# A change to a kernel

A Trainium2 kernel in raw Bass for eight cores. Each change is traced through the code before it is run; then its result is given, and at the end why.

## The inputs

From the reference program:

~~~python
kernel_name = 'mk_seq_postln_d1_jaxref_1024_aa1f2e'
def setup_inputs(seed: int = 0):
    np.random.seed(seed)
    _w = jnp.asarray
    def _L0_attn_setup():
        import jax, jax.numpy as jnp
        import numpy as np
        B, T, D = (8, 2048, 1024)
        K_SIZE = 1024
        key = jax.random.key(seed)
        ks = jax.random.split(key, 4)
        s = 0.02
        return {'minibatch': jax.random.normal(ks[0], (B, T, D), dtype=jnp.float32), 'Wq': jax.random.normal(ks[1], (D, K_SIZE), dtype=jnp.float32) * s, 'bq': jnp.zeros((K_SIZE,), dtype=jnp.float32), 'Wk': jax.random.normal(ks[2], (D, K_SIZE), dtype=jnp.float32) * s, 'bk': jnp.zeros((K_SIZE,), dtype=jnp.float32), 'Wv': jax.random.normal(ks[3], (D, D), dtype=jnp.float32) * s, 'bv': jnp.zeros((D,), dtype=jnp.float32)}
    _L0_attn_in = _L0_attn_setup()
    def _L0_ffn_setup():
        import jax, jax.numpy as jnp
        import numpy as np
        D_MODEL = 1024
        M = 64
        INNER = 16
        key = jax.random.key(seed)
        ks = jax.random.split(key, 9)
        def init(k, shape, fan_in):
            bound = 1.0 / np.sqrt(fan_in)
            return jax.random.uniform(k, shape, jnp.float32, -bound, bound)
        x = jax.random.normal(ks[0], (16, 4096, D_MODEL), dtype=jnp.float32)
        Win = init(ks[1], (D_MODEL, M), D_MODEL)
        bin_ = init(ks[2], (M,), D_MODEL)
        W1 = init(ks[3], (M, INNER), 1)
        b1 = init(ks[4], (M, INNER), 1)
        W2 = init(ks[5], (M, INNER), INNER)
        b2 = init(ks[6], (M,), INNER)
        Wout = init(ks[7], (M, D_MODEL), M)
        bout = init(ks[8], (D_MODEL,), M)
        return {'x': x, 'Win': Win, 'bin_': bin_, 'W1': W1, 'b1': b1, 'W2': W2, 'b2': b2, 'Wout': Wout, 'bout': bout}
    _L0_ffn_in = _L0_ffn_setup()
    _d = {
        "L0_attn_minibatch": _L0_attn_in["minibatch"],
        "L0_attn_Wq": _L0_attn_in["Wq"],
        "L0_attn_bq": _L0_attn_in["bq"],
        "L0_attn_Wk": _L0_attn_in["Wk"],
        "L0_attn_bk": _L0_attn_in["bk"],
        "L0_attn_Wv": _L0_attn_in["Wv"],
        "L0_attn_bv": _L0_attn_in["bv"],
        "L0_ffn_Win": _L0_ffn_in["Win"],
        "L0_ffn_bin_": _L0_ffn_in["bin_"],
        "L0_ffn_W1": _L0_ffn_in["W1"],
        "L0_ffn_b1": _L0_ffn_in["b1"],
        "L0_ffn_W2": _L0_ffn_in["W2"],
        "L0_ffn_b2": _L0_ffn_in["b2"],
        "L0_ffn_Wout": _L0_ffn_in["Wout"],
        "L0_ffn_bout": _L0_ffn_in["bout"],
    }
    _x0 = _d["L0_attn_minibatch"]
    _d["L0_attn_minibatch"] = jax.random.normal(jax.random.fold_in(jax.random.key(seed), 1), (8, 2048, 1024), dtype=_x0.dtype)
    del _x0
    return _d
~~~

## The kernel

This version passes the check below. Parts that the changes do not touch are left out, as marked.

~~~python
import numpy as np
import concourse.bass as bass
import concourse.mybir as mybir
from concourse.bass_utils import run_bass_kernel_spmd
from contextlib import ExitStack
F32 = mybir.dt.float32
BF16 = mybir.dt.bfloat16
AF = mybir.ActivationFunctionType
ALU = mybir.AluOpType
AX = mybir.AxisListType
T, D = 2048, 1024
NT, NDC = 16, 8
M, INNER = 64, 16
NXS = 8
VS = D + M
CW = [T - 128 * jc for jc in range(NT)]
COFF = [sum(CW[:jc]) for jc in range(NT)]
PTOT = sum(CW)
NCH = [2 if w > 1024 else 1 for w in CW]
CH0 = [sum(NCH[:jc]) for jc in range(NT)]
LATE = 12
NRA = 5
BANK6, BANK7 = 6 * 512, 7 * 512
def chunk(jc, c):
    return COFF[jc] + 1024 * c, min(1024, CW[jc] - 1024 * c)
# ... lines 26 to 47 left out
SLOT = big_slots()
BASE = [0, 1024, 2048]
def build_nc(debug=False):
    nc = bass.Bass("TRN2", target_bir_lowering=False)
    def din(name, shape):
        return nc.dram_tensor(name, shape, F32, kind="ExternalInput").ap()
    x_h = din("x", [T, D])
    xt_h = din("xt", [4, NDC, 128, 512])
    wqT_h = din("wqT", [D, D])
    wkT_h = din("wkT", [D, D])
    wv_h = din("wv", [D, D])
    wvT_h = din("wvT", [D, D])
    bq_h = din("bqT", [128, 8])
    bk_h = din("bkT", [128, 8])
    bv_h = din("bvT", [128, 8])
    bvr_h = din("bvr", [1, D])
    win_h = din("win", [D, M])
    bin_h = din("bin2", [128, 1])
    w1c_h = din("w1c", [128, 8])
    b1c_h = din("b1c", [128, 8])
    w2d_h = din("w2d", [128, 8 * M])
    b2c_h = din("b2c", [M, 1])
    wout_h = din("wout", [M, D])
    boutr_h = din("boutr", [1, D])
    mask_h = din("mask", [128, 128])
    ident_h = din("ident", [128, 128])
    z_h = nc.dram_tensor("z", [T, D], F32, kind="ExternalOutput").ap()
    left, right, sems = ExitStack(), ExitStack(), ExitStack()
    def sbl(name, shape, dtype):
        return left.enter_context(nc.sbuf_tensor(name + "_sb", shape, dtype, side="left"))
    def sem(name):
        return sems.enter_context(nc.semaphore(name))
    ps = left.enter_context(nc.psum_tensor("ps", [128, 4096], F32))
    xT = sbl("xT", [128, NDC * T], BF16)
    Kp = sbl("Kp", [128, NDC * T], BF16)
    V = sbl("V", [128, NT * VS], BF16)
    P = sbl("P", [128, PTOT], BF16)
    B = sbl("B", [128, NDC * D], BF16)
    bvb = sbl("bvb", [128, D], BF16)
    mask = sbl("mask", [128, 128], BF16)
    ident = sbl("ident", [128, 128], BF16)
    onesm = sbl("onesm", [128, 128], BF16)
    winc = sbl("winc", [128, NDC * M], BF16)
    winc2 = sbl("winc2", [128, NDC * M], BF16)
    WU = sbl("WU", [128, NDC * 65], BF16)
    w2d = sbl("w2d", [128, 8 * M], BF16)
# ... lines 94 to 96 left out
    b1x = sbl("b1x", [128, 8], F32)
    bin2 = sbl("bin2", [128, 1], F32)
    b2c = sbl("b2c", [M, 1], F32)
    b2x = sbl("b2x", [M, 1], F32)
    nb1 = sbl("nb1", [128, 8], F32)
    b1h = sbl("b1h", [128, 8], BF16)
    bq = sbl("bq", [128, 8], BF16)
    bk = sbl("bk", [128, 8], BF16)
    bv = sbl("bv", [128, 8], BF16)
    bvw = sbl("bvw", [128, M], F32)
    w_s = sbl("w_s", [128, 8], F32)
    qk_s = sbl("qk_s", [128, 1], F32)
    c_s = sbl("c_s", [128, 16], F32)
    eps = sbl("eps", [128, 1], F32)
    nm0 = sbl("nm0", [128, 16], F32)
# ... lines 112 to 127 left out
    wv = r1.enter_context(nc.sbuf_tensor("wv_sb", [128, NDC * D], BF16, side="right"))
    wkT = r1.enter_context(nc.sbuf_tensor("wkT_sb", [128, NDC * D], BF16, side="right"))
    wqT = r1.enter_context(nc.sbuf_tensor("wqT_sb", [128, NDC * D], BF16, side="right"))
    wvf = Kp[:, :].bitcast(F32)
    x0f = P[:, 0:8192].bitcast(F32)
    wvT = P[:, 8192:16384]
    bvrep = P[:, 16384:17408]
    bkrep = Kp[:, 0:D]
    winf = B[:, 0:2 * NDC * M].bitcast(F32)
    bvrf = B[M:M + 1, 2048:4096].bitcast(F32)
    bvrh = B[M:M + 1, 4096:5120]
    sWv = [sem(f"sWv{k}") for k in range(8)]
    sX0 = [sem(f"sX0_{k}") for k in range(8)]
    sX1 = [sem(f"sX1_{k}") for k in range(4)]
    sX2, sX3, sBv, sWvT = sem("sX2"), sem("sX3"), sem("sBv"), sem("sWvT")
    sWk = [sem(f"sWk{k}") for k in range(8)]
    sWq = [sem(f"sWq{k}") for k in range(8)]
    sCst, sFfn, sFb, sWin, sZst = sem("sCst"), sem("sFfn"), sem("sFb"), sem("sWin"), sem("sZst")
    sXs = [sem(f"sXs{k}") for k in range(NXS)]
    pV, pCs, pB, pW, pU, pK, pVw = (sem("pV"), sem("pCs"), sem("pB"), sem("pW"), sem("pU"),
                                    sem("pK"), sem("pVw"))
    pS, pSp, pR, pT, pG, pO = sem("pS"), sem("pSp"), sem("pR"), sem("pT"), sem("pG"), sem("pO")
    vX0, vV, vRep, vWc, vWu, vU, vVw, vSet, vOne = (
        sem("vX0"), sem("vV"), sem("vRep"), sem("vWc"), sem("vWu"), sem("vU"), sem("vVw"),
        sem("vSet"), sem("vOne"))
    vB1, vH, pB2 = sem("vB1"), sem("vH"), sem("pB2")
    vMax, vMin, vEb, vSum, vRc, vR0, vSc = (sem("vMax"), sem("vMin"), sem("vEb"), sem("vSum"),
                                            sem("vRc"), sem("vR0"), sem("vSc"))
    vY, vNm, vS, vG, vZp, vNm2, vZ = (sem("vY"), sem("vNm"), sem("vS"), sem("vG"), sem("vZp"),
                                      sem("vNm2"), sem("vZ"))
    aWv, aB, aK, aEx, aF0, aSq, aLn, aRs, aH, aSq2, aLn2, aRs2 = (
        sem("aWv"), sem("aB"), sem("aK"), sem("aEx"), sem("aF0"), sem("aSq"), sem("aLn"),
        sem("aRs"), sem("aH"), sem("aSq2"), sem("aLn2"), sem("aRs2"))
    pRh, pOh, vBn, vMv = sem("pRh"), sem("pOh"), sem("vBn"), sem("vMv")
    vRh, vZh = sem("vRh"), sem("vZh")
    vBr, pBv, aBv = sem("vBr"), sem("pBv"), sem("aBv")
    emptied = {}
    def pair(k):
        return ps[:, k * 1024:(k + 1) * 1024]
    csum = ps[:, BANK6:BANK6 + 64]
    bvwp = ps[:, BANK6 + 64:BANK6 + 128]
    wp, up, qkp = BANK6 + 128, BANK6 + 136, BANK6 + 144
    VWP = (1024, 1024 + 512, BANK6 + 256)
    BP = (3, 2, 0, 1, 2, 0, 1, 2)
    KP = (0, 1, 2, 0)
    VWT = ((0, 7), (7, 7), (14, 2))
    with nc.Block() as block:
        xT3 = xT[:, :].rearrange("p (c t) -> p c t", c=NDC)
        xt4 = xt_h.rearrange("b c p t -> b p c t")
        V3 = V[:, :].rearrange("p (t v) -> p t v", t=NT)
        WU3 = WU[:, :].rearrange("p (c m) -> p c m", c=NDC)
        @block.gpsimd
        def _(g):
            g.wait_ge(sX0[5], 16)
            for k in range(4):
                g.dma_start(out=xT3[:, 2 * k:2 * k + 2, 512:1024],
                            in_=xt4[1, :, 2 * k:2 * k + 2, :]).then_inc(sX1[k], 16)
            g.dma_start(out=xT3[:, :, 1024:1536], in_=xt4[2, :, :, :]).then_inc(sX2, 16)
            g.dma_start(out=xT3[:, :, 1536:2048], in_=xt4[3, :, :, :]).then_inc(sX3, 16)
            g.dma_start(out=bq[:, :], in_=bq_h).then_inc(sCst, 16)
            g.dma_start(out=bk[:, :], in_=bk_h).then_inc(sCst, 16)
            g.dma_start(out=bv[:, :], in_=bv_h).then_inc(sCst, 16)
            for kc in range(NDC):
                g.dma_start(out=wkT[:, kc * D:(kc + 1) * D],
                            in_=wkT_h[kc * 128:(kc + 1) * 128, :]).then_inc(sWk[kc], 16)
                g.dma_start(out=wqT[:, kc * D:(kc + 1) * D],
                            in_=wqT_h[kc * 128:(kc + 1) * 128, :]).then_inc(sWq[kc], 16)
            g.dma_start(out=wvT.rearrange("p (c o) -> p c o", c=NDC),
                        in_=wvT_h.rearrange("(c p) o -> p c o", p=128)).then_inc(sWvT, 16)
            g.dma_start(out=mask[:, :], in_=mask_h).then_inc(sFfn, 16)
            g.dma_start(out=ident[:, :], in_=ident_h).then_inc(sFfn, 16)
            g.dma_start(out=w2d[:, :], in_=w2d_h).then_inc(sFfn, 16)
            g.dma_start(out=wout[0:M, :], in_=wout_h).then_inc(sFfn, 16)
            g.dma_start(out=wout[M:M + 1, :], in_=boutr_h).then_inc(sFfn, 16)
        @block.tensor
        def _(t):
            def vmm(tt, vt, kc, k):
                return t.matmul(ps[:, k * 1024 + vt * 512:k * 1024 + vt * 512 + 512],
                                xT[:, kc * T + tt * 128:kc * T + tt * 128 + 128],
                                wv[:, kc * D + vt * 512:kc * D + vt * 512 + 512],
                                start=(kc == 0), stop=(kc == 7))
            t.wait_ge(vSet, 2)
            t.wait_ge(vBr, 1)
            for vt in range(2):
                ins = t.matmul(ps[:, 3 * 1024 + vt * 512:3 * 1024 + vt * 512 + 512],
                               gTs[M:M + 1, 0:128], bvrh[:, vt * 512:(vt + 1) * 512],
                               start=True, stop=True)
            ins.then_inc(pBv, 1)
            for kc in range(6):
                t.wait_ge(vX0, kc + 1)
                t.wait_ge(aWv, kc + 1)
                for tt in range(4):
                    if kc == 0 and tt == 3:
                        t.wait_ge(aBv, 1)
                    for vt in range(2):
                        vmm(tt, vt, kc, tt)
            t.wait_ge(vX0, 8)
            t.wait_ge(aWv, 8)
            for tt in range(4):
                for vt in range(2):
                    for kc in (6, 7):
                        ins = vmm(tt, vt, kc, tt)
                ins.then_inc(pV, 1)
            for h in range(2):
                for kc in range(NDC):
                    if h == 0 and kc % 2 == 0:
                        t.wait_ge(sX1[kc // 2], 16)
                    for tt in (4 + 2 * h, 5 + 2 * h):
                        if kc == 0:
                            t.wait_ge(vV, tt - 4 + 1)
                        for vt in range(2):
                            ins = vmm(tt, vt, kc, tt - 4)
                        if kc == 7:
                            ins.then_inc(pV, 1)
            for tt in range(8, 16):
                if tt == 8:
                    t.wait_ge(sX2, 16)
                if tt == 12:
                    t.wait_ge(sX3, 16)
                k = (tt - 8) % 3
                t.wait_ge(vV, 4 + k + 1 if tt < 11 else tt - 3 + 1)
                for vt in range(2):
                    for kc in range(NDC):
                        ins = vmm(tt, vt, kc, k)
                ins.then_inc(pV, 1)
                if tt == 13:
                    t.wait_ge(vV, 8)
                    t.wait_ge(vOne, 2)
                    t.wait_ge(sWin, 16)
                    for kc in range(NDC):
                        ins = t.matmul(csum, onesm[:, :], winc2[:, kc * M:(kc + 1) * M],
                                       start=(kc == 0), stop=(kc == 7))
                    ins.then_inc(pCs, 1)
            t.wait_ge(sCst, 48)
            def bmm(dc, h, kc):
                o = BP[dc] * 1024 + h * 512
                return t.matmul(ps[:, o:o + 512],
                                wkT[:, kc * D + dc * 128:kc * D + dc * 128 + 128],
                                wqT[:, kc * D + h * 512:kc * D + h * 512 + 512],
                                start=(kc == 0), stop=(kc == 7))
            t.wait_ge(vWc, 1)
            for kc in range(6):
                t.wait_ge(sWk[kc], 16)
                t.wait_ge(sWq[kc], 16)
                for dc in range(4):
                    if kc == 0 and dc >= 1:
                        t.wait_ge(vV, 13 + dc)
                    for h in range(2):
                        bmm(dc, h, kc)
            t.wait_ge(sWk[6], 16)
            t.wait_ge(sWq[6], 16)
            t.wait_ge(sWk[7], 16)
            t.wait_ge(sWq[7], 16)
            for dc in range(4):
                for h in range(2):
                    for kc in (6, 7):
                        ins = bmm(dc, h, kc)
                ins.then_inc(pB, 1)
            for dc in range(4, NDC):
                t.wait_ge(aB, (2, 3, 4, 5)[dc - 4])
                for h in range(2):
                    for kc in range(NDC):
                        ins = bmm(dc, h, kc)
                ins.then_inc(pB, 1)
                for d2 in (2 * dc - 8, 2 * dc - 7):
                    for kc in range(NDC):
                        t.matmul(ps[:, wp + d2:wp + d2 + 1],
                                 wqT[:, kc * D + d2 * 128:kc * D + d2 * 128 + 128],
                                 bk[:, kc:kc + 1], start=(kc == 0), stop=(kc == 7))
                    for kc in range(NDC):
                        t.matmul(ps[:, up + d2:up + d2 + 1],
                                 wkT[:, kc * D + d2 * 128:kc * D + d2 * 128 + 128],
                                 bq[:, kc:kc + 1], start=(kc == 0), stop=(kc == 7))
            t.wait_ge(vRep, 2)
            for kc in range(NDC):
                t.matmul(ps[:, qkp:qkp + 1], bkrep[:, kc * 128:(kc + 1) * 128],
                         bq[:, kc:kc + 1], start=(kc == 0), stop=(kc == 7))
            t.wait_ge(vWc, 2)
            for kc in range(NDC):
                ins = t.matmul(bvwp, bvrep[:, kc * 128:(kc + 1) * 128],
                               winc[:, kc * M:(kc + 1) * M], start=(kc == 0), stop=(kc == 7))
            ins.then_inc(pW, 1)
            t.wait_ge(sWvT, 16)
            for dc in range(NDC):
                for kc in range(NDC):
# ... lines 313 to 316 left out
            for u in range(4):
                k = KP[u]
                if u == 0:
                    t.wait_ge(aB, 8)
                if u == 3:
                    t.wait_ge(aK, 2)
# ... lines 323 to 347 left out
        def _(v):
            v.memset(onesm[:, :], -1.0 / D).then_inc(vOne, 1)
            v.memset(eps[:, :], 1e-5).then_inc(vSet, 1)
            v.memset(gTs[M:M + 1, :], 1.0).then_inc(vSet, 1)
            v.wait_ge(sBv, 16)
            v.tensor_copy(bvrh, bvrf).then_inc(vBr, 1)
            for kc in range(NDC):
                v.wait_ge(sX0[kc], 16)
                v.tensor_copy(xT3[:, kc, 0:512], x0f[:, kc * 512:(kc + 1) * 512]).then_inc(vX0, 1)
            v.wait_ge(aBv, 1)
            def vevac(tt, k):
                v.wait_ge(pV, tt + 1)
                v.tensor_tensor(V3[:, tt, 0:D], pair(k), bvb[:, :], ALU.add).then_inc(vV, 1)
            for tt in range(8):
                vevac(tt, tt % 4)
            for tt in range(8, 16):
                vevac(tt, (tt - 8) % 3)
                if tt == 11:
                    v.wait_ge(sWin, 16)
                    v.tensor_copy(winc2[:, :], winf).then_inc(vOne, 1)
                if tt == 14:
                    v.wait_ge(pCs, 1)
                    v.tensor_tensor(winc[:, :].rearrange("p (c m) -> p c m", c=NDC),
                                    winf.rearrange("p (c m) -> p c m", c=NDC),
                                    csum.unsqueeze(1).to_broadcast([128, NDC, M]),
                                    ALU.add).then_inc(vWc, 1)
                    v.wait_ge(vWc, 1)
                    v.tensor_scalar(winc2[:, :], winc[:, :], 2.0, None, ALU.mult).then_inc(vWc, 1)
            v.wait_ge(sFb, 64)
            v.scalar_tensor_tensor(b1x[:, :], w1c[:, :], bin2[:, 0:1], b1c[:, :],
                                   ALU.mult, ALU.add).then_inc(vB1, 1)
            v.wait_ge(vB1, 1)
            v.tensor_scalar(nb1[:, :], b1x[:, :], -1.0, None, ALU.mult).then_inc(vB1, 1)
            v.tensor_copy(b1h[:, :], b1x[:, :]).then_inc(vB1, 1)
            v.wait_ge(sCst, 48)
            v.tensor_copy(bkrep.rearrange("p (c m) -> p c m", c=NDC),
                          bk[:, :].unsqueeze(2).to_broadcast([128, NDC, 128])).then_inc(vRep, 1)
            v.tensor_copy(bvrep.rearrange("p (c m) -> p c m", c=NDC),
                          bv[:, :].unsqueeze(2).to_broadcast([128, NDC, 128])).then_inc(vRep, 1)
            v.wait_ge(pW, 1)
            v.tensor_copy(w_s[:, :], ps[:, wp:wp + 8]).then_inc(vWu, 1)
            v.tensor_copy(WU3[:, :, 64:65], ps[:, up:up + 8].unsqueeze(2)).then_inc(vWu, 1)
            v.tensor_copy(qk_s[:, :], ps[:, qkp:qkp + 1]).then_inc(vWu, 1)
            v.tensor_copy(bvw[:, :], bvwp).then_inc(vWu, 1)
            v.wait_ge(pU, 1)
            v.tensor_copy(WU3[:, :, 0:M],
                          ps[:, BANK7:BANK7 + 512].rearrange("p (c m) -> p c m", c=NDC)
                          ).then_inc(vU, 2)
            v.wait_ge(vWu, 4)
            for n in range(3):
                t0, nt = VWT[n]
                src = ps[:, VWP[n]:VWP[n] + nt * 65].rearrange("p (t m) -> p t m", t=nt)
                v.wait_ge(pVw, n + 1)
                v.tensor_scalar(c_s[:, t0:t0 + nt].unsqueeze(2), src[:, :, 64:65], qk_s[:, 0:1],
                                None, ALU.add).then_inc(vVw, 1)
                v.tensor_tensor(V3[:, t0:t0 + nt, D:VS], src[:, :, 0:M],
                                bvw[:, :].unsqueeze(1).to_broadcast([128, nt, M]),
                                ALU.add).then_inc(vVw, 1)
        def k_evac(a, n, k):
            nt, u = n // 4, n % 4
            a.wait_ge(pK, n + 1)
            for h in range(2):
                oc = 2 * u + h
                a.activation(Kp[:, oc * T + nt * 512:oc * T + nt * 512 + 512],
                             ps[:, k * 1024 + h * 512:k * 1024 + h * 512 + 512],
                             AF.Identity, bias=w_s[:, oc:oc + 1], scale=1.0).then_inc(aK, 1)
        @block.scalar
        def _(a):
            a.dma_start(out=bvrf, in_=bvr_h).then_inc(sBv, 16)
            for kc in range(NDC):
                a.wait_ge(sWv[kc], 16)
                a.activation(wv[:, kc * D:(kc + 1) * D], wvf[:, kc * D:(kc + 1) * D],
                             AF.Identity).then_inc(aWv, 1)
                if kc == 0:
                    a.wait_ge(pBv, 1)
                    a.activation(bvb[:, :], pair(3), AF.Identity).then_inc(aBv, 1)
            for dc in range(NDC):
                a.wait_ge(pB, dc + 1)
                a.activation(B[:, dc * D:(dc + 1) * D], pair(BP[dc]),
                             AF.Identity).then_inc(aB, 1)
            a.wait_ge(vWu, 1)
            for u in range(4):
                k_evac(a, u, KP[u])
        @block.sync
        def _(s):
            for kc in range(NDC):
                s.dma_start(out=wvf[:, kc * D:(kc + 1) * D],
                            in_=wv_h[kc * 128:(kc + 1) * 128, :]).then_inc(sWv[kc], 16)
                s.dma_start(out=x0f[:, kc * 512:(kc + 1) * 512],
                            in_=xt_h[0, kc, :, :]).then_inc(sX0[kc], 16)
            s.wait_ge(sX1[0], 16)
            s.dma_start(out=winf.rearrange("p (c m) -> p c m", c=NDC),
                        in_=win_h.rearrange("(c p) m -> p c m", p=128)).then_inc(sWin, 16)
            s.dma_start(out=w1c[:, :], in_=w1c_h).then_inc(sFb, 16)
            s.dma_start(out=b1c[:, :], in_=b1c_h).then_inc(sFb, 16)
            s.dma_start(out=bin2[:, :], in_=bin_h).then_inc(sFb, 16)
            s.dma_start(out=b2c[:, :], in_=b2c_h).then_inc(sFb, 16)
        r1.close()
        def sbr(name, shape, dtype):
            return right.enter_context(nc.sbuf_tensor(name + "_sb", shape, dtype, side="right"))
        xs = sbr("xs", [128, NXS * D], F32)
        HT = sbr("HT", [128, 2 * D], BF16)
# ... lines 450 to 452 left out
        def xsl(it):
            return xs[:, (it % NXS) * D:(it % NXS + 1) * D]
        sp_ps = ps[:, BANK6:BANK6 + M]
        st_ps = ps[:, BANK7:BANK7 + 128]
        s2_ps = ps[:, BANK6 + 128:BANK6 + 256]
        def sb_tok(it):
            return sb2[:, (it % 2) * 128:(it % 2 + 1) * 128]
# ... lines 460 to 462 left out
        def _(t):
            def into(k, done):
                t.wait_ge(*emptied[k])
                emptied[k] = done
# ... lines 467 to 485 left out
            def kprime(n):
                nt, u = n // 4, n % 4
                k = SLOT["k", n]
                into(k, (aK, 2 * n + 2))
                for h in range(2):
                    oc = 2 * u + h
                    for kc in range(NDC):
                        ins = t.matmul(ps[:, k * 1024 + h * 512:k * 1024 + h * 512 + 512],
                                       B[:, kc * D + oc * 128:kc * D + oc * 128 + 128],
                                       xT[:, kc * T + nt * 512:kc * T + nt * 512 + 512],
                                       start=(kc == 0), stop=(kc == 7))
                ins.then_inc(pK, 1)
            def read_s(it):
# ... lines 499 to 509 left out
                ins.then_inc(pSp, 1)
            def read_v(it, vt, lo, hi):
                k = SLOT["r", it]
                if vt == 0 and lo == 0:
# ... lines 514 to 526 left out
            def ffn_t(it):
                t.wait_ge(vS, it + 1)
                if it == 0:
                    t.wait_ge(vB1, 4)
                t.matmul(s2_ps, sb_tok(it), ident[:, :], start=True, stop=True)
                t.matmul(st_ps, sb_tok(it), ident[:, :], start=True, stop=True).then_inc(pT, 1)
            def ffn_g(it):
                t.wait_ge(aH, NRA * (it + 1))
                t.wait_ge(vH, (8 - NRA) * (it + 1))
                for k in range(8):
                    ins = t.matmul(g_ps, w2d[:, k * M:(k + 1) * M],
                                   HT[:, (it % 2) * D + k * 128:(it % 2) * D + (k + 1) * 128],
                                   start=(k == 0), stop=(k == 7))
                ins.then_inc(pG, 1)
            def ffn_o(it):
                k = SLOT["o", it]
                t.wait_ge(vG, it + 1)
                into(k, (vZp, it + 1))
                for vt in range(2):
                    ins = t.matmul(ps[:, k * 1024 + vt * 512:k * 1024 + vt * 512 + 512],
                                   gTs[:, (it % 2) * 128:(it % 2 + 1) * 128],
                                   wout[:, vt * 512:(vt + 1) * 512], start=True, stop=True)
                    if it == 15 and vt == 0:
                        ins.then_inc(pOh, 1)
                ins.then_inc(pO, 1)
            def ffn_g_last(it):
                for n, k in enumerate((0, 5, 1, 6, 2, 7, 3, 4)):
                    if k < NRA:
                        t.wait_ge(aH, NRA * it + k + 1)
                    else:
                        t.wait_ge(vH, (8 - NRA) * it + k - NRA + 1)
                    ins = t.matmul(g15_ps, w2d[:, k * M:(k + 1) * M],
                                   HT[:, (it % 2) * D + k * 128:(it % 2) * D + (k + 1) * 128],
                                   start=(n == 0), stop=(n == 7))
                ins.then_inc(pG, 1)
# ... lines 562 to 607 left out
        def _(v):
            def smax(jc, c):
# ... lines 610 to 627 left out
                v.scalar_tensor_tensor(eb[:, 2 * jc + c:2 * jc + c + 1], src[:, jc:jc + 1],
                                       c_s[:, jc:jc + 1], c_s[:, jc:jc + 1],
                                       ALU.subtract, ALU.add).then_inc(vEb, 1)
            def scale(jc):
                if NCH[jc] == 2:
                    v.wait_ge(aF0, jc + 1)
                    v.wait_ge(aEx, CH0[jc] + 2)
                    v.scalar_tensor_tensor(St[:, jc:jc + 1], S_s[:, 2 * jc:2 * jc + 1],
                                           f0[:, jc:jc + 1], S_s[:, 2 * jc + 1:2 * jc + 2],
                                           ALU.mult, ALU.add).then_inc(vSum, 1)
                    v.wait_ge(vSum, jc + 1)
                    v.reciprocal(R1[:, jc:jc + 1], St[:, jc:jc + 1]).then_inc(vRc, 1)
                    v.wait_ge(vRc, jc + 1)
                    v.tensor_tensor(R0[:, jc:jc + 1], R1[:, jc:jc + 1], f0[:, jc:jc + 1],
                                    ALU.mult).then_inc(vR0, 1)
                    off, w = chunk(jc, 1)
                    v.tensor_scalar(P[:, off:off + w], P[:, off:off + w], R1[:, jc:jc + 1],
                                    1.0 / 32.0, ALU.mult, ALU.mult).then_inc(vSc, 1)
                    v.wait_ge(vR0, jc + 1)
                    off, w = chunk(jc, 0)
                    v.tensor_scalar(P[:, off:off + w], P[:, off:off + w], R0[:, jc:jc + 1],
                                    1.0 / 32.0, ALU.mult, ALU.mult).then_inc(vSc, 1)
                else:
                    v.wait_ge(aEx, CH0[jc] + 1)
# ... lines 652 to 654 left out
                    v.tensor_scalar(P[:, off:off + w], P[:, off:off + w], R1[:, jc:jc + 1],
                                    1.0 / 32.0, ALU.mult, ALU.mult).then_inc(vSc, 1)
            def resid(it):
                v.wait_ge(sXs[it % NXS], 16 * (it // NXS + 1))
                v.wait_ge(pR, it + 1)
                v.scalar_tensor_tensor(xsl(it), xsl(it), 2.0, pair(SLOT["r", it]),
                                       ALU.mult, ALU.add,
                                       accum_out=ysum[:, it:it + 1]).then_inc(vY, 1)
                v.wait_ge(vY, it + 1)
                v.tensor_scalar(nmean[:, it:it + 1], ysum[:, it:it + 1], -1.0 / D, None,
                                ALU.mult).then_inc(vNm, 1)
            def sev(it):
                v.wait_ge(aRs, it + 1)
                v.wait_ge(pSp, it + 1)
                if it >= 2:
                    v.wait_ge(pT, it - 1)
                v.tensor_scalar(sb_tok(it).rearrange("p (h m) -> p h m", h=2),
                                sp_ps.unsqueeze(1).to_broadcast([128, 2, M]),
                                rstd[:, it:it + 1], None, ALU.mult).then_inc(vS, 1)
            def gev(it):
                v.wait_ge(pG, it + 1)
                if it >= 2:
                    v.wait_ge(pO, it - 1)
                v.tensor_scalar(gTs[0:M, (it % 2) * 128:(it % 2) * 128 + 128],
                                g15_ps if it == 15 else g_ps,
                                b2x[:, 0:1], None, ALU.add).then_inc(vG, 1)
            def vrelu(it):
                v.wait_ge(pT, it + 1)
                if it >= 2:
                    v.wait_ge(pG, it - 1)
                for k in range(NRA, 8):
                    v.tensor_scalar(HT[:, (it % 2) * D + k * 128:(it % 2) * D + (k + 1) * 128],
                                    s2_ps, w1c[:, k:k + 1], nb1[:, k:k + 1],
                                    ALU.mult, ALU.max).then_inc(vH, 1)
            def zpre(it):
                v.wait_ge(pO, it + 1)
                v.scalar_tensor_tensor(xsl(it), xsl(it), rstd[:, it:it + 1],
                                       pair(SLOT["o", it]), ALU.mult, ALU.add,
                                       accum_out=ysum[:, 16 + it:17 + it]).then_inc(vZp, 1)
                v.wait_ge(vZp, it + 1)
                v.tensor_scalar(nmean[:, 16 + it:17 + it], ysum[:, 16 + it:17 + it], -1.0 / D,
                                None, ALU.mult).then_inc(vNm2, 1)
            def half(a, h):
                return a[:, h * 512:(h + 1) * 512]
            def resid_half(it, h):
                if h == 0:
                    v.wait_ge(sXs[it % NXS], 16 * (it // NXS + 1))
                    v.wait_ge(pRh, 1)
                else:
                    v.wait_ge(pR, it + 1)
                v.scalar_tensor_tensor(half(xsl(it), h), half(xsl(it), h), 2.0,
                                       half(pair(SLOT["r", it]), h),
                                       ALU.mult, ALU.add).then_inc(vRh, 1)
                v.wait_ge(vRh, h + 1)
                v.bn_stats(bst[:, 0, 6 * h:6 * h + 6], half(xsl(it), h)).then_inc(vBn, 1)
            def zpre_half(it, h):
                if h == 0:
                    v.wait_ge(pOh, 1)
                else:
                    v.wait_ge(pO, it + 1)
                v.scalar_tensor_tensor(half(xsl(it), h), half(xsl(it), h), rstd[:, it:it + 1],
                                       half(pair(SLOT["o", it]), h), ALU.mult, ALU.add
                                       ).then_inc(vZh, 1)
                v.wait_ge(vZh, h + 1)
                v.bn_stats(bst[:, 1, 6 * h:6 * h + 6], half(xsl(it), h)).then_inc(vBn, 1)
            def moments(n):
                v.wait_ge(vBn, 2 * n + 2)
                v.bn_aggr(mv[:, n, :], bst[:, n, :]).then_inc(vMv, 1)
            def norm2_half(it, h):
                v.wait_ge(aRs2, it + 1)
                v.tensor_scalar(half(xsl(it), h), half(xsl(it), h), mv[:, 1, 0:1],
                                rstd[:, 16 + it:17 + it], ALU.subtract, ALU.mult).then_inc(vZ, 1)
            def norm2(it):
                v.wait_ge(aRs2, it + 1)
                v.tensor_scalar(xsl(it), xsl(it), nmean[:, 16 + it:17 + it],
                                rstd[:, 16 + it:17 + it], ALU.add, ALU.mult).then_inc(vZ, 1)
            v.wait_ge(pB2, 1)
            v.tensor_tensor(b2x[:, :], b2c[:, :], ps[0:M, BANK7:BANK7 + 1],
                            ALU.add).then_inc(vB1, 1)
            v.wait_ge(vB1, 4)
            for s in range(LATE):
# ... lines 736 to 785 left out
            def sexp(jc, c):
                off, w = chunk(jc, c)
                n = CH0[jc] + c
                b = BASE[SLOT["s", jc, c]]
                a.wait_ge(vEb, n + 1)
                a.activation(P[:, off:off + w], ps[:, b:b + w], AF.Exp,
                             bias=eb[:, 2 * jc + c:2 * jc + c + 1], scale=1.0,
                             accum_out=S_s[:, 2 * jc + c:2 * jc + c + 1]).then_inc(aEx, 1)
                if c == 1:
                    a.activation(f0[:, jc:jc + 1], nm0[:, jc:jc + 1], AF.Exp,
                                 bias=nmr[:, jc:jc + 1], scale=-1.0).then_inc(aF0, 1)
# ... lines 797 to 820 left out
            def root(it, n, sLn, sRs):
                a.wait_ge(vMv, n + 1)
                a.activation(lnv[:, 16 * n + it:16 * n + it + 1], mv[:, n, 1:2], AF.Ln,
                             bias=eps[:, 0:1], scale=1.0).then_inc(sLn, 1)
                a.wait_ge(sLn, it + 1)
                a.activation(rstd[:, 16 * n + it:16 * n + it + 1],
                             lnv[:, 16 * n + it:16 * n + it + 1], AF.Exp,
                             scale=-0.5).then_inc(sRs, 1)
            def relu(it):
                a.wait_ge(pT, it + 1)
                if it >= 2:
                    a.wait_ge(pG, it - 1)
                for k in range(NRA):
                    a.activation(HT[:, (it % 2) * D + k * 128:(it % 2) * D + (k + 1) * 128],
                                 st_ps, AF.Relu, bias=b1x[:, k:k + 1],
                                 scale=w1c[:, k:k + 1]).then_inc(aH, 1)
# ... lines 837 to 865 left out
        def _(s):
            s.wait_ge(pU, 1)
            for it in range(NXS):
                s.dma_start(out=xsl(it), in_=x_h[it * 128:(it + 1) * 128, :]
                            ).then_inc(sXs[it], 16)
            for it in range(NT):
                if it == NT - 1:
                    for h in range(2):
                        s.wait_ge(vZ, it + h + 1)
                        s.dma_start(out=z_h[it * 128:(it + 1) * 128, h * 512:(h + 1) * 512],
                                    in_=xsl(it)[:, h * 512:(h + 1) * 512]).then_inc(sZst, 16)
                    break
                s.wait_ge(vZ, it + 1)
                s.dma_start(out=z_h[it * 128:(it + 1) * 128, :], in_=xsl(it)).then_inc(sZst, 16)
                if it + NXS < NT:
                    s.wait_ge(sZst, 16 * (it + 1))
                    s.dma_start(out=xsl(it + NXS),
                                in_=x_h[(it + NXS) * 128:(it + NXS + 1) * 128, :]
                                ).then_inc(sXs[it % NXS], 16)
            s.wait_ge(sZst, 16 * (NT + 1))
# ... lines 886 to 889 left out
def _host_layout(inputs):
    f32 = np.float32
    def get(name):
        return np.asarray(inputs[name], dtype=f32)
    def by_half(a):
        return a.reshape(M, 8, 2).transpose(2, 0, 1).reshape(128, 8)
    w2d = np.zeros((2, M, 8, M), dtype=f32)
    rows = np.arange(M)
    w2 = by_half(get("L0_ffn_W2")).reshape(2, M, 8)
    for hh in range(2):
        w2d[hh, rows, :, rows] = w2[hh]
    at = np.arange(128)
    d = {
        "wqT": get("L0_attn_Wq").T,
        "wkT": get("L0_attn_Wk").T,
        "wv": get("L0_attn_Wv"),
        "wvT": get("L0_attn_Wv").T,
        "bqT": get("L0_attn_bq").reshape(8, 128).T,
        "bkT": get("L0_attn_bk").reshape(8, 128).T,
        "bvT": get("L0_attn_bv").reshape(8, 128).T,
        "bvr": get("L0_attn_bv").reshape(1, D),
        "win": get("L0_ffn_Win"),
        "bin2": np.tile(get("L0_ffn_bin_").reshape(M, 1), (2, 1)),
        "w1c": by_half(get("L0_ffn_W1")),
        "b1c": by_half(get("L0_ffn_b1")),
        "w2d": w2d.reshape(128, 8 * M),
        "b2c": get("L0_ffn_b2").reshape(M, 1),
        "wout": get("L0_ffn_Wout"),
        "boutr": get("L0_ffn_bout").reshape(1, D),
        "mask": np.where(at[None, :] >= at[:, None], f32(0.0), f32(-1e30)),
        "ident": np.eye(128, dtype=f32),
    }
    return {k: np.ascontiguousarray(a) for k, a in d.items()}
def kernel(**inputs):
    xfull = np.ascontiguousarray(np.asarray(inputs["L0_attn_minibatch"], dtype=np.float32))
    shared = _host_layout(inputs)
    nc = build_nc()
# ... lines 927 to 936 left out
~~~

## The check

Each version is built for the chip and then run in the instruction-level simulator with its race detector on. The run must end, and the outputs must be finite and agree with the reference within bounds. A version can fail by a data race, a semaphore race, a deadlock, NaN or inf, wrong values, a read of memory that it has not written, or a refusal by the build. The simulator fills memory that was never written with NaN and refuses most reads of bytes that still belong to an earlier tile.

## Change 1, to the kernel above

~~~diff
--- before.py
+++ after.py
@@ -55,13 +55,11 @@
     xt_h = din("xt", [4, NDC, 128, 512])
     wqT_h = din("wqT", [D, D])
     wkT_h = din("wkT", [D, D])
-    wv_h = din("wv", [D, D])
+    wv_h = din("wv", [2, NDC, 128, 512])
     wvT_h = din("wvT", [D, D])
-    bq_h = din("bqT", [128, 8])
-    bk_h = din("bkT", [128, 8])
-    bv_h = din("bvT", [128, 8])
+    bqkv_h = din("bqkv", [128, 24])
     bvr_h = din("bvr", [1, D])
-    win_h = din("win", [D, M])
+    win_h = din("win", [128, NDC * M])
     bin_h = din("bin2", [128, 1])
     w1c_h = din("w1c", [128, 8])
     b1c_h = din("b1c", [128, 8])
@@ -100,9 +98,7 @@
     b2x = sbl("b2x", [M, 1], F32)
     nb1 = sbl("nb1", [128, 8], F32)
     b1h = sbl("b1h", [128, 8], BF16)
-    bq = sbl("bq", [128, 8], BF16)
-    bk = sbl("bk", [128, 8], BF16)
-    bv = sbl("bv", [128, 8], BF16)
+    bqkv = sbl("bqkv", [128, 24], BF16)
     bvw = sbl("bvw", [128, M], F32)
     w_s = sbl("w_s", [128, 8], F32)
     qk_s = sbl("qk_s", [128, 1], F32)
@@ -133,13 +129,17 @@
     wvT = P[:, 8192:16384]
     bvrep = P[:, 16384:17408]
     bkrep = Kp[:, 0:D]
-    winf = B[:, 0:2 * NDC * M].bitcast(F32)
+    winf = P[:, 0:2 * NDC * M].bitcast(F32)
+    x1f = P[:, 8192:16384].bitcast(F32)
+    bq, bk, bv = bqkv[:, 0:8], bqkv[:, 8:16], bqkv[:, 16:24]
     bvrf = B[M:M + 1, 2048:4096].bitcast(F32)
     bvrh = B[M:M + 1, 4096:5120]
-    sWv = [sem(f"sWv{k}") for k in range(8)]
+    sWv = [[sem(f"sWv{vt}_{k}") for k in range(8)] for vt in range(2)]
     sX0 = [sem(f"sX0_{k}") for k in range(8)]
-    sX1 = [sem(f"sX1_{k}") for k in range(4)]
-    sX2, sX3, sBv, sWvT = sem("sX2"), sem("sX3"), sem("sBv"), sem("sWvT")
+    sX1 = [sem(f"sX1_{k}") for k in range(8)]
+    sX2 = [sem(f"sX2_{k}") for k in range(4)]
+    sX3 = [sem(f"sX3_{k}") for k in range(4)]
+    sBv, sWvT, aX1 = sem("sBv"), sem("sWvT"), sem("aX1")
     sWk = [sem(f"sWk{k}") for k in range(8)]
     sWq = [sem(f"sWq{k}") for k in range(8)]
     sCst, sFfn, sFb, sWin, sZst = sem("sCst"), sem("sFfn"), sem("sFb"), sem("sWin"), sem("sZst")
@@ -168,7 +168,7 @@
     bvwp = ps[:, BANK6 + 64:BANK6 + 128]
     wp, up, qkp = BANK6 + 128, BANK6 + 136, BANK6 + 144
     VWP = (1024, 1024 + 512, BANK6 + 256)
-    BP = (3, 2, 0, 1, 2, 0, 1, 2)
+    BP = (0, 1, 2, 3, 0, 1, 2, 0)
     KP = (0, 1, 2, 0)
     VWT = ((0, 7), (7, 7), (14, 2))
     with nc.Block() as block:
@@ -178,20 +178,18 @@
         WU3 = WU[:, :].rearrange("p (c m) -> p c m", c=NDC)
         @block.gpsimd
         def _(g):
-            g.wait_ge(sX0[5], 16)
-            for k in range(4):
-                g.dma_start(out=xT3[:, 2 * k:2 * k + 2, 512:1024],
-                            in_=xt4[1, :, 2 * k:2 * k + 2, :]).then_inc(sX1[k], 16)
-            g.dma_start(out=xT3[:, :, 1024:1536], in_=xt4[2, :, :, :]).then_inc(sX2, 16)
-            g.dma_start(out=xT3[:, :, 1536:2048], in_=xt4[3, :, :, :]).then_inc(sX3, 16)
-            g.dma_start(out=bq[:, :], in_=bq_h).then_inc(sCst, 16)
-            g.dma_start(out=bk[:, :], in_=bk_h).then_inc(sCst, 16)
-            g.dma_start(out=bv[:, :], in_=bv_h).then_inc(sCst, 16)
+            g.wait_ge(sX1[2], 16)
+            for b, sXb in ((2, sX2), (3, sX3)):
+                for k in range(4):
+                    g.dma_start(out=xT3[:, 2 * k:2 * k + 2, b * 512:b * 512 + 512],
+                                in_=xt4[b, :, 2 * k:2 * k + 2, :]).then_inc(sXb[k], 16)
+            g.dma_start(out=bqkv[:, :], in_=bqkv_h).then_inc(sCst, 16)
             for kc in range(NDC):
                 g.dma_start(out=wkT[:, kc * D:(kc + 1) * D],
                             in_=wkT_h[kc * 128:(kc + 1) * 128, :]).then_inc(sWk[kc], 16)
                 g.dma_start(out=wqT[:, kc * D:(kc + 1) * D],
                             in_=wqT_h[kc * 128:(kc + 1) * 128, :]).then_inc(sWq[kc], 16)
+            g.wait_ge(aX1, 8)
             g.dma_start(out=wvT.rearrange("p (c o) -> p c o", c=NDC),
                         in_=wvT_h.rearrange("(c p) o -> p c o", p=128)).then_inc(sWvT, 16)
             g.dma_start(out=mask[:, :], in_=mask_h).then_inc(sFfn, 16)
@@ -213,65 +211,46 @@
                                gTs[M:M + 1, 0:128], bvrh[:, vt * 512:(vt + 1) * 512],
                                start=True, stop=True)
             ins.then_inc(pBv, 1)
-            for kc in range(6):
-                t.wait_ge(vX0, kc + 1)
-                t.wait_ge(aWv, kc + 1)
-                for tt in range(4):
-                    if kc == 0 and tt == 3:
-                        t.wait_ge(aBv, 1)
-                    for vt in range(2):
-                        vmm(tt, vt, kc, tt)
-            t.wait_ge(vX0, 8)
-            t.wait_ge(aWv, 8)
-            for tt in range(4):
+            def vpass(b, vt):
+                for kc in range(6):
+                    landed(b, vt, kc)
+                    for i in range(4):
+                        if kc == 0 and b == 0 and i == 3:
+                            t.wait_ge(aBv, 1)
+                        if kc == 0 and b >= 1:
+                            t.wait_ge(vV, 8 * (b - 1) + 4 * vt + i + 1)
+                        vmm(4 * b + i, vt, kc, i)
+                landed(b, vt, 6)
+                landed(b, vt, 7)
+                for i in range(4):
+                    for kc in (6, 7):
+                        ins = vmm(4 * b + i, vt, kc, i)
+                    ins.then_inc(pV, 1)
+            def landed(b, vt, kc):
+                if b == 0:
+                    if vt == 0:
+                        t.wait_ge(vX0, kc + 1)
+                    t.wait_ge(aWv, 8 * vt + kc + 1)
+                if b == 1 and vt == 0:
+                    t.wait_ge(aX1, kc + 1)
+                if b >= 2 and vt == 0:
+                    t.wait_ge((sX2, sX3)[b - 2][kc // 2], 16)
+            for b in range(4):
                 for vt in range(2):
-                    for kc in (6, 7):
-                        ins = vmm(tt, vt, kc, tt)
-                ins.then_inc(pV, 1)
-            for h in range(2):
-                for kc in range(NDC):
-                    if h == 0 and kc % 2 == 0:
-                        t.wait_ge(sX1[kc // 2], 16)
-                    for tt in (4 + 2 * h, 5 + 2 * h):
-                        if kc == 0:
-                            t.wait_ge(vV, tt - 4 + 1)
-                        for vt in range(2):
-                            ins = vmm(tt, vt, kc, tt - 4)
-                        if kc == 7:
-                            ins.then_inc(pV, 1)
-            for tt in range(8, 16):
-                if tt == 8:
-                    t.wait_ge(sX2, 16)
-                if tt == 12:
-                    t.wait_ge(sX3, 16)
-                k = (tt - 8) % 3
-                t.wait_ge(vV, 4 + k + 1 if tt < 11 else tt - 3 + 1)
-                for vt in range(2):
-                    for kc in range(NDC):
-                        ins = vmm(tt, vt, kc, k)
-                ins.then_inc(pV, 1)
-                if tt == 13:
-                    t.wait_ge(vV, 8)
-                    t.wait_ge(vOne, 2)
-                    t.wait_ge(sWin, 16)
-                    for kc in range(NDC):
-                        ins = t.matmul(csum, onesm[:, :], winc2[:, kc * M:(kc + 1) * M],
-                                       start=(kc == 0), stop=(kc == 7))
-                    ins.then_inc(pCs, 1)
-            t.wait_ge(sCst, 48)
+                    vpass(b, vt)
+            t.wait_ge(sCst, 16)
             def bmm(dc, h, kc):
                 o = BP[dc] * 1024 + h * 512
                 return t.matmul(ps[:, o:o + 512],
                                 wkT[:, kc * D + dc * 128:kc * D + dc * 128 + 128],
                                 wqT[:, kc * D + h * 512:kc * D + h * 512 + 512],
                                 start=(kc == 0), stop=(kc == 7))
-            t.wait_ge(vWc, 1)
             for kc in range(6):
                 t.wait_ge(sWk[kc], 16)
                 t.wait_ge(sWq[kc], 16)
                 for dc in range(4):
-                    if kc == 0 and dc >= 1:
-                        t.wait_ge(vV, 13 + dc)
+                    if kc == 0:
+                        t.wait_ge(vV, 29 + dc)
                     for h in range(2):
                         bmm(dc, h, kc)
             t.wait_ge(sWk[6], 16)
@@ -284,12 +263,19 @@
                         ins = bmm(dc, h, kc)
                 ins.then_inc(pB, 1)
             for dc in range(4, NDC):
-                t.wait_ge(aB, (2, 3, 4, 5)[dc - 4])
+                t.wait_ge(aB, (1, 2, 3, 5)[dc - 4])
                 for h in range(2):
                     for kc in range(NDC):
                         ins = bmm(dc, h, kc)
                 ins.then_inc(pB, 1)
-                for d2 in (2 * dc - 8, 2 * dc - 7):
+                if dc == 5:
+                    t.wait_ge(aB, 4)
+                    t.wait_ge(vOne, 2)
+                    for kc in range(NDC):
+                        ins = t.matmul(csum, onesm[:, :], winc2[:, kc * M:(kc + 1) * M],
+                                       start=(kc == 0), stop=(kc == 7))
+                    ins.then_inc(pCs, 1)
+                for d2 in ((), (0, 1), (2, 3, 4), (5, 6, 7))[dc - 4]:
                     for kc in range(NDC):
                         t.matmul(ps[:, wp + d2:wp + d2 + 1],
                                  wqT[:, kc * D + d2 * 128:kc * D + d2 * 128 + 128],
@@ -355,35 +341,33 @@
                 v.wait_ge(sX0[kc], 16)
                 v.tensor_copy(xT3[:, kc, 0:512], x0f[:, kc * 512:(kc + 1) * 512]).then_inc(vX0, 1)
             v.wait_ge(aBv, 1)
-            def vevac(tt, k):
-                v.wait_ge(pV, tt + 1)
-                v.tensor_tensor(V3[:, tt, 0:D], pair(k), bvb[:, :], ALU.add).then_inc(vV, 1)
-            for tt in range(8):
-                vevac(tt, tt % 4)
-            for tt in range(8, 16):
-                vevac(tt, (tt - 8) % 3)
-                if tt == 11:
+            for n in range(32):
+                tt, vt = 4 * (n // 8) + n % 4, n // 4 % 2
+                v.wait_ge(pV, n + 1)
+                v.tensor_tensor(V3[:, tt, vt * 512:vt * 512 + 512],
+                                pair(n % 4)[:, vt * 512:vt * 512 + 512],
+                                bvb[:, vt * 512:vt * 512 + 512], ALU.add).then_inc(vV, 1)
+                if n == 19:
                     v.wait_ge(sWin, 16)
                     v.tensor_copy(winc2[:, :], winf).then_inc(vOne, 1)
-                if tt == 14:
-                    v.wait_ge(pCs, 1)
-                    v.tensor_tensor(winc[:, :].rearrange("p (c m) -> p c m", c=NDC),
-                                    winf.rearrange("p (c m) -> p c m", c=NDC),
-                                    csum.unsqueeze(1).to_broadcast([128, NDC, M]),
-                                    ALU.add).then_inc(vWc, 1)
-                    v.wait_ge(vWc, 1)
-                    v.tensor_scalar(winc2[:, :], winc[:, :], 2.0, None, ALU.mult).then_inc(vWc, 1)
             v.wait_ge(sFb, 64)
             v.scalar_tensor_tensor(b1x[:, :], w1c[:, :], bin2[:, 0:1], b1c[:, :],
                                    ALU.mult, ALU.add).then_inc(vB1, 1)
             v.wait_ge(vB1, 1)
             v.tensor_scalar(nb1[:, :], b1x[:, :], -1.0, None, ALU.mult).then_inc(vB1, 1)
             v.tensor_copy(b1h[:, :], b1x[:, :]).then_inc(vB1, 1)
-            v.wait_ge(sCst, 48)
+            v.wait_ge(sCst, 16)
             v.tensor_copy(bkrep.rearrange("p (c m) -> p c m", c=NDC),
-                          bk[:, :].unsqueeze(2).to_broadcast([128, NDC, 128])).then_inc(vRep, 1)
+                          bk.unsqueeze(2).to_broadcast([128, NDC, 128])).then_inc(vRep, 1)
             v.tensor_copy(bvrep.rearrange("p (c m) -> p c m", c=NDC),
-                          bv[:, :].unsqueeze(2).to_broadcast([128, NDC, 128])).then_inc(vRep, 1)
+                          bv.unsqueeze(2).to_broadcast([128, NDC, 128])).then_inc(vRep, 1)
+            v.wait_ge(pCs, 1)
+            v.tensor_tensor(winc[:, :].rearrange("p (c m) -> p c m", c=NDC),
+                            winf.rearrange("p (c m) -> p c m", c=NDC),
+                            csum.unsqueeze(1).to_broadcast([128, NDC, M]),
+                            ALU.add).then_inc(vWc, 1)
+            v.wait_ge(vWc, 1)
+            v.tensor_scalar(winc2[:, :], winc[:, :], 2.0, None, ALU.mult).then_inc(vWc, 1)
             v.wait_ge(pW, 1)
             v.tensor_copy(w_s[:, :], ps[:, wp:wp + 8]).then_inc(vWu, 1)
             v.tensor_copy(WU3[:, :, 64:65], ps[:, up:up + 8].unsqueeze(2)).then_inc(vWu, 1)
@@ -414,13 +398,19 @@
         @block.scalar
         def _(a):
             a.dma_start(out=bvrf, in_=bvr_h).then_inc(sBv, 16)
+            for vt in range(2):
+                for kc in range(NDC):
+                    o = kc * D + vt * 512
+                    a.wait_ge(sWv[vt][kc], 16)
+                    a.activation(wv[:, o:o + 512], wvf[:, o:o + 512],
+                                 AF.Identity).then_inc(aWv, 1)
+                    if vt == 0 and kc == 0:
+                        a.wait_ge(pBv, 1)
+                        a.activation(bvb[:, :], pair(3), AF.Identity).then_inc(aBv, 1)
             for kc in range(NDC):
-                a.wait_ge(sWv[kc], 16)
-                a.activation(wv[:, kc * D:(kc + 1) * D], wvf[:, kc * D:(kc + 1) * D],
-                             AF.Identity).then_inc(aWv, 1)
-                if kc == 0:
-                    a.wait_ge(pBv, 1)
-                    a.activation(bvb[:, :], pair(3), AF.Identity).then_inc(aBv, 1)
+                a.wait_ge(sX1[kc], 16)
+                a.activation(xT3[:, kc, 512:1024], x1f[:, kc * 512:(kc + 1) * 512],
+                             AF.Identity).then_inc(aX1, 1)
             for dc in range(NDC):
                 a.wait_ge(pB, dc + 1)
                 a.activation(B[:, dc * D:(dc + 1) * D], pair(BP[dc]),
@@ -431,13 +421,18 @@
         @block.sync
         def _(s):
             for kc in range(NDC):
-                s.dma_start(out=wvf[:, kc * D:(kc + 1) * D],
-                            in_=wv_h[kc * 128:(kc + 1) * 128, :]).then_inc(sWv[kc], 16)
+                s.dma_start(out=wvf[:, kc * D:kc * D + 512],
+                            in_=wv_h[0, kc, :, :]).then_inc(sWv[0][kc], 16)
                 s.dma_start(out=x0f[:, kc * 512:(kc + 1) * 512],
                             in_=xt_h[0, kc, :, :]).then_inc(sX0[kc], 16)
-            s.wait_ge(sX1[0], 16)
-            s.dma_start(out=winf.rearrange("p (c m) -> p c m", c=NDC),
-                        in_=win_h.rearrange("(c p) m -> p c m", p=128)).then_inc(sWin, 16)
+            for kc in range(NDC):
+                s.dma_start(out=wvf[:, kc * D + 512:(kc + 1) * D],
+                            in_=wv_h[1, kc, :, :]).then_inc(sWv[1][kc], 16)
+            for kc in range(NDC):
+                s.dma_start(out=x1f[:, kc * 512:(kc + 1) * 512],
+                            in_=xt_h[1, kc, :, :]).then_inc(sX1[kc], 16)
+            s.wait_ge(vX0, 8)
+            s.dma_start(out=winf, in_=win_h).then_inc(sWin, 16)
             s.dma_start(out=w1c[:, :], in_=w1c_h).then_inc(sFb, 16)
             s.dma_start(out=b1c[:, :], in_=b1c_h).then_inc(sFb, 16)
             s.dma_start(out=bin2[:, :], in_=bin_h).then_inc(sFb, 16)
@@ -902,13 +897,12 @@
     d = {
         "wqT": get("L0_attn_Wq").T,
         "wkT": get("L0_attn_Wk").T,
-        "wv": get("L0_attn_Wv"),
+        "wv": get("L0_attn_Wv").reshape(NDC, 128, 2, 512).transpose(2, 0, 1, 3),
         "wvT": get("L0_attn_Wv").T,
-        "bqT": get("L0_attn_bq").reshape(8, 128).T,
-        "bkT": get("L0_attn_bk").reshape(8, 128).T,
-        "bvT": get("L0_attn_bv").reshape(8, 128).T,
+        "bqkv": np.concatenate([get("L0_attn_" + n).reshape(8, 128).T
+                                for n in ("bq", "bk", "bv")], axis=1),
         "bvr": get("L0_attn_bv").reshape(1, D),
-        "win": get("L0_ffn_Win"),
+        "win": get("L0_ffn_Win").reshape(NDC, 128, M).transpose(1, 0, 2).reshape(128, NDC * M),
         "bin2": np.tile(get("L0_ffn_bin_").reshape(M, 1), (2, 1)),
         "w1c": by_half(get("L0_ffn_W1")),
         "b1c": by_half(get("L0_ffn_b1")),
~~~

### Trace

1. The hunks, in order.
 - DRAM inputs: `wv_h` becomes [2, 8, 128, 512], the three biases become `bqkv_h` [128, 24], and `win_h` becomes [128, 512].
 - SBUF: `bqkv` replaces three tiles. `winf` moves from B to P[0:1024]. `x1f` is P[8192:16384], the bytes of `wvT`.
 - Semaphores: `sWv` becomes 2x8, `sX1` 8, `sX2` and `sX3` 4 each, and `aX1` is new.
 - `BP` becomes (0,1,2,3,0,1,2,0).
 - gpsimd: x blocks 2 and 3 in quarters, one bias DMA, and a wait on `aX1` before `wvT`.
 - tensor: `vpass(b, vt)` replaces the V loops, csum moves to dc == 5, the wait on `vWc` 1 is dropped, and the d2 columns are regrouped.
 - vector: 32 half evacuations, with the `winc` arithmetic moved after them.
 - scalar: weight casts by halves, then casts of x1.
 - sync: new load order. Host: new layouts.

2. Layouts. `reshape(NDC, 128, 2, 512).transpose(2, 0, 1, 3)` makes `wv_h[vt, kc]` the rows kc*128.. and columns vt*512.., which match `wvf[:, kc*D + vt*512 ...]`. The win reshape gives partition p, column c*64+m, as `winf` is read. The bias columns 0:8, 8:16 and 16:24 follow the order bq, bk, bv. The sync loads move F32 to F32. The casting load of `bqkv` is on gpsimd, where the Trainium skill (DMA page) requires a cast to be.

3. Do the reused P bytes collide? `winf` covers `x0f` chunk 0. Sync issues it after `s.wait_ge(vX0, 8)`, when every chunk has been copied. `x1f` covers columns 8192:16384, beyond `x0f`. `wvT` lands there after `g.wait_ge(aX1, 8)`, when all eight casts are complete. `bvrep` starts at 16384. The later exp writes into P follow `vEb`, which vector raises after its `winf` reads. These overlaps are closed.

4. First trips of `vpass`. For b=0, vt=0, kc=0 the waits are `vX0` 1 and `aWv` 1, and i=3 waits for `aBv`, because pair 3 still holds the bias product. For vt=1, kc=7 the wait is `aWv` 16, which is the sixteenth weight cast. For b=1 the wait is `aX1` kc+1. For b=2, kc=5 it is `sX2[2]`, the DMA of chunks 4 and 5. Every moving operand has a producer wait.

5. Reuse of PSUM by `vpass`. Tile i, half vt occupies bank 2i+vt, so each open accumulation group has its own bank. At b=1, vt=0, i=0 the wait is `vV` 1, evacuation n=0 of bank 0. At b=2, vt=1, i=2 it is 8+4+2+1=15, evacuation n=14: pair 2, half 1, the previous user. At b=3, vt=1, i=3 it is 24, n=23, bank 7. The vector formula gives tt=4*(n//8)+n%4 and vt=n//4%2, which agrees with the order of the `pV` increments. Closed.

6. The B product. dc=0..3 use pairs 0..3 and wait for `vV` 29..32. The last evacuations of pair dc are n=24+dc and n=28+dc, so the count is right. dc=4,5,6 wait for `aB` 1,2,3, the evacuations of pairs 0,1,2. dc=7 returns to pair 0 and waits for `aB` 5, which is dc=4. The scalar loop evacuates `pair(BP[dc])` in that order.

7. Is there a cycle of waits? Scalar casts all weights and x1 before evacuating B, and needs only sync loads and `pBv`. Vector at n=19 waits for `sWin`, which depends on `vX0` 8, already raised. Gpsimd starts from `sX1[2]`, a sync load, and issues wkT and wqT before its `aX1` wait. Vector waits for `pCs` after `vRep`. Tensor reaches csum with `aB` 4 and `vOne` 2, neither of which needs `pCs`. No cycle appears. A wait on `sCst` inside left-out lines cannot be checked.

8. csum at dc == 5. `t.wait_ge(aB, 4)` releases banks 6 and 7 from dc=3. `vOne` 2 means `winc2` holds the copy of `winf`. The group writes BANK6+0:64 and its last matmul raises `pCs`. The later rewrite of `winc2` by vector follows `pCs`, so that operand is safe.

9. What does tensor do directly after `ins.then_inc(pCs, 1)`? It runs d2 in (0, 1), with matmuls into `ps[:, wp + d2:wp + d2 + 1]` and `up + d2`. With `wp = BANK6 + 128` and `up = BANK6 + 136` these are columns of bank 6 on all 128 partitions. No wait stands between csum and these 32 matmuls.

10. What does vector do on `pCs`? `v.wait_ge(pCs, 1)` is followed by the `winc` `tensor_tensor` that reads `csum.unsqueeze(1).to_broadcast(...)`, 64 columns of bank 6 read eight times. This read can start as soon as the last csum matmul completes, just when tensor is writing wp and up in the same bank and quadrants. Its completion raises `vWc` to 1, but tensor's only remaining wait on that semaphore is `t.wait_ge(vWc, 2)`, after all d2 groups and qkp.

11. Could another wait order the two? After csum come the d2 groups 0 and 1, then `aB` 3 (already met), dc=6, d2 2..4, `aB` 5, dc=7, d2 5..7, then `vRep` 2. `vRep` is raised before vector's csum read, so it does not help. Before the change, `t.wait_ge(vWc, 1)` stood ahead of the B product and all wp/up writes came after it. That wait was removed.

12. Do disjoint columns save it? The Trainium skill's PSUM page says that a TensorE write with a VectorE read in one bank and quadrant is a collision even at disjoint columns, and that the reader mostly gets wrong data. The d2 matmuls also use `start=(kc == 0)`, which clears only written-bits, so the csum data itself is not erased. The fault is bank access, not overwriting.

13. Other bank 6 and 7 users: qkp follows on tensor, and bvwp waits for `vWc` 2, after vector has read csum. The vector reads of wp, up, qkp and bvwp come after `pW`. The BANK7 product for U follows dc=3's evacuation through `aB` 4. The waits around the third `VWP` slot are left out. `bkrep` in Kp is written after `pV` 32, hence after all `wvf` casts.

14. Weighing. The loads, aliases, counts and pair rotation hold together. The fault met first is the unordered bank 6 access: vector reads csum while tensor writes wp/up, with the ordering wait gone. The release by `pCs` puts the two streams side by side on nearly every schedule. The forecast is a data race as a PSUM bank conflict; the remaining doubt is whether the detector works by bank or by bytes.

Verdict before the run: it fails with a data race (chance of passing: 23 in 100).

### Result

The version failed with a data race.

~~~text
PsumBankConflict: PSUM bank conflict (core 0): DVE READ(ps) and the earlier PE WRITE(ps) both use PSUM bank 6, partitions 0-31, and nothing orders them: the earlier instruction is PE instruction #391 and engine DVE is only synchronized with PE instructions through #362.
Prior Instruction I-572 :  PE Matmult out=[dt.float32@ps_set+3209:[[4096, 128], [1, 1]]] in=[dt.bfloat16@bqkv_sb_set+4:[[24, 128], [1, 1]], dt.bfloat16@wkT_sb_set+4224:[[8192, 128], [1, 128]]] start_tensor_calc=False stop_tensor_calc=False tile_size=(128, 128) tile_position=(0, 0) 
Current Instruction I-1085 : DVE TensorTensor out=[dt.bfloat16@winc_sb_set:[[512, 128], [1, 512]]] in=[dt.float32@P_sb_set:[[8704, 128], [1, 512]], dt.float32@ps_set+3072:[[4096, 128], [0, 8], [1, 64]]] op=AluOpType.add  update:S[vWc]++1
~~~

## Trying a fix

Steps 9 to 11 found it. PE writes column 3209 = BANK6 + 137, the `up` column of d2 = 1; DVE reads `csum` from 3072. A repair must order that read before the first d2 matmul; waiting there for `vWc` 1 leaves the early B product unheld.

~~~diff
--- before.py
+++ after.py
@@ -276,4 +276,5 @@
                                        start=(kc == 0), stop=(kc == 7))
                     ins.then_inc(pCs, 1)
+                    t.wait_ge(vWc, 1)
                 for d2 in ((), (0, 1), (2, 3, 4), (5, 6, 7))[dc - 4]:
                     for kc in range(NDC):
~~~

`vWc` reaches 1 only when the `winc` read of `csum` is complete, so all wp and up writes follow it. Vector needs `pCs`, `sFb`, `sCst` and the evacuations, all obtainable before this wait, so no cycle appears. The second `vWc` increment follows vector's own wait for the first. The main doubt is a fault hidden in the left-out lines after the U product, where the new `BP` rotation changes which pairs are last used. Chance of passing: 87 in 100.

The patched version passed the check.

The pass confirms that a wait on `vWc` 1 between csum and the d2 groups removes the conflict, and that no cycle or further fault shows in the simulator; the patched version was not run on a chip. It cures the fault. The "must" in the try is too strict: vector could also read `csum` after the d2 and qkp groups, on a new increment that tensor raises before it waits for `vWc` 2. Tensor gives up the overlap of vector's `winc` read with d2 0 and 1. The wait, with those two groups behind it, could also stand after dc=6's product, which uses pair 2.

## Why change 1 failed

The deciding rule is in the message and the Trainium skill's PSUM page: two engines in one bank and quadrant must be ordered, even at disjoint columns. The passing kernel kept `t.wait_ge(vWc, 1)` ahead of the B product, so every wp and up write came after vector's read; the change deleted it. By that page a chip would likely be harmed too, with a collision error and wrong data in `winc` (not run).

The trace in hindsight. The forecast was right, and steps 9 to 11 decided it. The counts recompute: 32 matmuls for two d2 values, `vV` 15 and 24, `aWv` 16, `aB` 5 for dc=7. The doubt in step 14, bank or bytes, is settled: the message blames bank 6 although columns 3072 to 3135 and 3209 do not overlap. Step 13 left open waits that stand in left-out lines, and step 7 a wait that might have stood there; the pass of the patched version shows no fault there in the simulator. "nearly every schedule" in step 14 is an estimate without timing.

To carry over. When a small PSUM product and its reader are moved among other matmuls, list every access by another engine to that bank and quadrant, at any column, and find the wait that keeps it apart from the read; a deleted wait may have been that one.
